# A change to a kernel

A Trainium2 kernel in raw Bass. Each change is traced through the code before it is run; then its result is given, and at the end why.

## The inputs

The reference program's inputs, by name, type and shape:

~~~text
L0_attn_hidden_states: float32 [8, 256, 256]
L0_attn_w_qa: float32 [192, 256]
L0_attn_q_a_ln_w: float32 [192]
L0_attn_w_qb: float32 [3072, 192]
L0_attn_w_kva: float32 [128, 256]
L0_attn_kv_a_ln_w: float32 [64]
L0_attn_w_kvb: float32 [4096, 64]
L0_attn_w_o: float32 [256, 2048]
L0_ffn_gate_w: float32 [8, 256]
L0_ffn_shared_wg: float32 [352, 256]
L0_ffn_shared_wu: float32 [352, 256]
L0_ffn_shared_wd: float32 [256, 352]
L0_ffn_exp_wg: float32 [8, 176, 256]
L0_ffn_exp_wu: float32 [8, 176, 256]
L0_ffn_exp_wd: float32 [8, 256, 176]
~~~

## The kernel

This version passes the check below. Parts that the changes do not touch are left out, as marked.

~~~python
from contextlib import ExitStack
import numpy as np
import concourse.bass as bass
from concourse import mybir
F32 = mybir.dt.float32
F32R = mybir.dt.float32r
I32 = mybir.dt.int32
U32 = mybir.dt.uint32
ALU = mybir.AluOpType
ACT = mybir.ActivationFunctionType
AX = mybir.AxisListType
P = 128
HID = 256
KH = HID // P
NSEQ, SEQ = 8, 256
TPS = SEQ // P
NT = NSEQ * TPS
NE, EFF, SFF = 8, 176, 352
TOPK, TOPK_SCALE = 2, 2.5
NH, QLR, KVL, DN, DR, DV = 16, 192, 64, 128, 64, 128
HG = 4
NHG = NH // HG
NUNIT = 3
# ... lines 24 to 60 left out
def build(nc, d, out):
    with ExitStack() as ctx:
        def sb(name, shape, dt=F32, c=ctx):
            return c.enter_context(nc.sbuf_tensor(name, shape, dt))
# ... lines 65 to 75 left out
        ident = sb("ident", [P, P])
        mask = sb("mask", [P, P])
        before = sb("before", [P, P], F32R)
# ... lines 79 to 86 left out
        cos = sb("cos", [P, TPS, DR])
        sin = sb("sin", [P, TPS, DR])
# ... lines 89 to 139 left out
        nmax = sb("nmax", [P, NUNIT, HG], c=apart)
        rsum = sb("rsum", [P, NUNIT, HG], c=apart)
        rcp = sb("rcp", [P, NUNIT, HG], c=apart)
# ... lines 143 to 165 left out
        rhh = sb("rhh", [P, 2, 2 * P], F32R, c=tile_bufs)
        rhl = sb("rhl", [P, 2, P], F32R, c=tile_bufs)
        yb = sb("yb", [P, NY, HID], c=tile_bufs)
        tile_bufs.close()
        outs = ExitStack()
        yg = sb("yg", [P, NYG, TOPK * HID], c=outs)
        outs.close()
        outw = ExitStack()
        yg_first = sb("yg_first", [P, TOPK * HID], c=outw)
        wo_raw = sb("wo_raw", [P, NH, HID], c=outw)
        outw.close()
        xn = sb("xn", [P, NT, ROW])
        sb("behind_xn", [P, HID])
        late = ExitStack()
        qth = sb("qth", [P, HG, P], F32R, c=late)
        qtl = sb("qtl", [P, HG, P], F32R, c=late)
        prob = sb("prob", [P, NUNIT, 512], c=late)
        pt0 = sb("pt0", [P, HG, SEQ], c=late)
# ... lines 184 to 189 stand in the diff
        rot1_raw = sb("rot1_raw", [P, NH, DR], c=raws)
        rot2_raw = sb("rot2_raw", [P, NH, DR], c=raws)
        kvbk_raw = sb("kvbk_raw", [P, NH, KVL], c=raws)
        kvbv_raw = sb("kvbv_raw", [P, NH // 2, 192], c=raws)
        raws.close()
        spent = ExitStack()
        sb("before_spent", [P, NH, 2 * P], c=spent)
        yg_rot = sb("yg_rot", [P, 2 * TPS, TOPK * HID], c=spent)
        yg_kv = sb("yg_kv", [P, 2, TOPK * HID], c=spent)
        spent.close()
        hid_a = sb("hid_a", [P, 7, SFF])
        first_raws = ExitStack()
        gs_raw = sb("gs_raw", [P, KH, NE + 2 * SFF], c=first_raws)
        wsd_raw = sb("wsd_raw", [P, 3, HID], c=first_raws)
        wqa_raw = sb("wqa_raw", [P, KH, QA], c=first_raws)
        first_raws.close()
        hid_b = sb("hid_b", [P, NT - 7, SFF])
        silu = sb("silu", [P, 2, SFF])
# ... lines 208 to 239 left out
        B = [ctx.enter_context(nc.psum_tensor(f"B{i}", [P, 512], F32)) for i in range(8)]
# ... lines 241 to 265 left out
        sp_yr = [sem(f"sp_yr{i}") for i in range(2 * TPS)]
# ... lines 267 to 319 left out
        v_c = sem("v_c")
# ... lines 321 to 344 left out
        t_q = sem("t_q")
        a_q = sem("a_q")
        v_q = sem("v_q")
# ... lines 348 to 355 left out
        g_n = sem("g_n")
# ... lines 357 to 362 left out
        v_ux = sem("v_ux")
        HIGH = ["gate", "up", "sd", "e10", "qa", "e11", "e00", "e01", "wa", "wb"]
        def high_done(eng, name):
            eng.wait_ge(a_wh, HIGH.index(name) + 1)
        def low_done(eng, name):
            eng.wait_ge(v_wl, HIGH.index(name) + 1)
        GATE = slice(0, NE + SFF)
        UP = slice(NE + SFF, NE + 2 * SFF)
        def weight(name):
            if name in ("gate", "up"):
                c = GATE if name == "gate" else UP
                return gs_raw[:, :, c], gs_h[:, :, c], gs_l[:, :, c]
            if name == "qa":
                return wqa_raw[:, :, :], wqa_h[:, :, :], wqa_l[:, :, :]
            if name == "wa":
                return wea_raw[:, :, :], wea_h[:, :, :], wea_l[:, :, :]
            if name == "wb":
                return web_raw[:, :, :], web_1[:, :, :], web_2[:, :, :]
# ... lines 381 to 386 stand in the diff
            return BATCHES[b][1] // 2 + 1
        def turned_logits(g):
            return B[(0, 4)[g % 2]][0:NE, 0:2 * P], silu[0:NE, g % 2, 0:2 * P]
        def first_outputs(t):
            if t < 2 * TPS:
                return yg_rot[:, t, :], sp_yr[t]
            i = (t - 2 * TPS) % 3
            return (yg_kv[:, i, :] if i < 2 else yg_first[:, :]), sp_yk[i]
        def split3(mm, out_, lh, ll, rh, rl, start, stop, **kw):
            mm(out_, lh, rh, start=start, stop=False, **kw)
            mm(out_, lh, rl, start=False, stop=False, **kw)
            return mm(out_, ll, rh, start=False, stop=stop, **kw)
        block = ctx.enter_context(nc.Block())
        out_v = out.rearrange("b (h p) d -> p (b h) d", p=P)
        x_v = d["x"].rearrange("b (h p) d -> p (b h) d", p=P)
        def pairs(eng, first, last, body):
            body(first, first % 2, True, False)
            with eng.Fori(first + 1, last - 1, 2) as i:
                body(i, (first + 1) % 2, False, False)
                body(i + 1, first % 2, False, False)
            body(last, last % 2, False, True)
        @block.sync
        def _(sp):
# ... lines 410 to 412 left out
            load(ident, "ident", sp_id)
# ... lines 414 to 451 left out
            def ffn(f):
# ... lines 453 to 467 left out
                for s in range(NS):
# ... lines 469 to 473 left out
                    if f == 0 and 0 <= s - 8 < NRAW:
                        if s == 8:
                            sp.wait_ge(v_x, NT)
                        dst, src = raw_parts[s - 8]
                        sp.dma_start(dst, src).then_inc(sp_a1, 16)
# ... lines 479 to 491 left out
            for t in range(NT):
                if t == 2 * TPS:
                    sp.wait_ge(t_w, 4)
                if t >= 2 * TPS + 3:
                    sp.wait_ge(g_f, t - 3 - 2 * TPS + 1)
                place, s_ = first_outputs(t)
                sp.dma_start(place, yt_v[:, t, :]).then_inc(s_, 16)
# ... lines 499 to 505 left out
            for t in range(NT):
                if t % 2:
                    sp.wait_ge(g_c, t // 2 + 1)
                else:
                    sp.wait_ge(v_c, 2 * TPS + t // 2 + 1)
# ... lines 511 to 515 left out
        def _(pe):
            mm, tr = nc.tensor.matmul, nc.tensor.transpose
            def xt(f, t):
# ... lines 519 to 522 left out
                for k in range(KH):
                    last = tr(B[6 + t % 2][:, k * P:(k + 1) * P], xn[:, t, k * P:(k + 1) * P], ident[:, :])
                last.then_inc(t_xt, 1)
            def gates(f, g):
# ... lines 527 to 529 left out
                if g == 0 and f == 1:
                    pe.wait_ge(a_t, NUNIT * NHG * NSEQ)
                if g >= 2:
                    pe.wait_ge(a_lt, f * NG + g - 1)
                for k in range(KH):
                    last = split3(mm, turned_logits(g)[0], gs_h[:, k, 0:NE], gs_l[:, k, 0:NE],
# ... lines 536 to 538 left out
            def logits(f, g):
                pe.wait_ge(a_lt, f * NG + g + 1)
                bank = [LOGITS[b] for b, (a, z) in enumerate(BATCHES) if a <= 2 * g < z][0]
                for j in range(2):
                    t = 2 * g + j
                    last = tr(bank[:, t * NE:(t + 1) * NE], turned_logits(g)[1][:, j * P:(j + 1) * P], ident[0:NE, 0:NE])
                last.then_inc(t_l, 1)
            def up(f, t):
# ... lines 547 to 553 left out
                for c, bank, s_ in ((slice(NE, NE + SFF), B[t % 2], t_g), (UP, B[2 + t % 2], t_u)):
                    for k in range(KH):
                        last = split3(mm, bank[:, 0:SFF], xh_all[f][:, t, k, :], xl_all[f][:, t, k, :],
                                      gs_h[:, k, c], gs_l[:, k, c], k == 0, k == KH - 1)
                    last.then_inc(s_, 1)
            def ffn(f):
                T0, S0, R0 = f * NT, f * NS, f * len(BATCHES)
                def rank(b):
# ... lines 562 to 567 left out
                    mm(B[5][:, 0:NE * (z - a)], before[:, :], member[:, a:z, :].rearrange("p t e -> p (t e)"),
                       start=True, stop=False)
                    for t in range(z - 1):
                        c = max(a, t + 1)
                        last = mm(B[5][:, NE * (c - a):NE * (z - a)], ones[:, :],
                                  member[:, t, :].unsqueeze(1).broadcast_to([P, z - c, NE]), start=False, stop=t == z - 2)
                    last.then_inc(t_rank, 1)
                def count():
                    pe.wait_ge(v_mems, f + 1)
                    mm(B[6][:, 0:NE], ones[:, :].bitcast(F32), members[:, :], start=True, stop=True).then_inc(t_count, 1)
                HT = (4, 7)
                def ht(t):
# ... lines 580 to 584 left out
                    for i, (c, w) in enumerate(SHARED_CHUNKS):
                        last = tr(B[HT[t % 2]][0:w, i * P:(i + 1) * P], hid(t)[:, c:c + w], ident[:, :])
                    last.then_inc(t_ht, 1)
                def down(t, after):
# ... lines 589 to 593 left out
                    for i, (c, w) in enumerate(SHARED_CHUNKS):
                        last = split3(mm, B[2 + t % 2][:, 0:HID], hth[0:w, t % 2, i, :], htl[0:w, t % 2, i, :],
# ... lines 596 to 629 left out
                def rx(s):
# ... lines 631 to 633 left out
                    for k in range(KH):
                        last = tr(B[6 + s % 2][:, k * P:(k + 1) * P], xs[:, s % NXS, k * P:(k + 1) * P], ident[:, :])
# ... lines 636 to 638 left out
                def rup(s):
# ... lines 640 to 648 left out
                    for k in range(KH):
                        last = split3(mm, B[s % 2][:, 0:2 * EFF], rxh[:, s % 2, k, :], rxl[:, s % 2, k, :],
                                      of(we_h[:, k, :, :], s), of(we_l[:, k, :, :], s), k == 0, k == KH - 1)
                    last.then_inc(t_ru, 1)
                def rht(s):
# ... lines 654 to 656 left out
                    tr(B[2 + s % 2][:, 0:P], rhid[:, s % 2, 0:P], ident[:, :])
                    tr(B[2 + s % 2][:, P:2 * P], rhid[:, s % 2, P:2 * P],
                       ident[:, :]).then_inc(t_rt, 1)
                def rdown(s):
# ... lines 661 to 671 left out
                    split3(mm, y, ha, rhl[:, s % 2, :], of(wea_h, s), of(wea_l, s), True, False)
                    mm(y, hb, of(web_1, s), start=False, stop=False)
                    mm(y, hb, of(web_2, s), start=False, stop=True).then_inc(t_ry, 1)
# ... lines 675 to 695 left out
            def query_weights(c):
                for h in range(NH):
                    last = mm(B[2 * c + h // 8][:, (h % 8) * KVL:(h % 8 + 1) * KVL],
# ... lines 699 to 701 left out
            def output_weights(q):
                for p in range(2 * q, 2 * q + 2):
                    for e in range(2):
                        last = mm(B[WVO_BANK[q]][:, (p % 2) * HID:(p % 2 + 1) * HID], kvbv_raw[:, p, 64 * e:64 * e + P],
                                  (wo_first if p < NH // 4 else wo_raw)[:, 2 * p + e, :], start=(e == 0), stop=(e == 1))
                last.then_inc(t_w, 1)
            def attention():
                def transpose_x(b):
                    pe.wait_ge(v_axn, b + 1)
                    for j in range(2):
                        for k in range(KH):
                            last = tr(B[6 + j][:, k * P:(k + 1) * P], xn2[:, j, k * P:(k + 1) * P], ident[:, :])
                        last.then_inc(t_ax, 1)
                def down_projections(b, c=None):
                    for j in range(2):
# ... lines 717 to 719 left out
                        for k in range(KH):
                            last = split3(mm, B[6 + j][:, 0:QA], xh[j][:, k, :], xl[j][:, k, :],
                                          wqa_h[:, k, :], wqa_l[:, k, :], k == 0, k == KH - 1)
                        last.then_inc(t_qa, 1)
                def transpose_latents(b):
                    pe.wait_ge(v_cq, b + 1)
                    for j in range(2):
                        for k in range(3):
                            last = tr(B[6 + j][:, k * P:(k + 1) * P], cq[:, j, k, :], ident[:, :])
                        last.then_inc(t_at, 1)
                def queries(gi, par, j):
                    cs = slice(512 * gi, 512 * gi + 512)
                    split3(mm, B[6 + j][:, :], th[par][:, 0, j, :], tl[par][:, 0, j, :], wq1_h[:, cs], wq1_l[:, cs],
                           True, False)
                    mm(B[6 + j][:, :], th[par][:, 1, j, :], wq2[:, cs], start=False, stop=False)
                    mm(B[6 + j][:, :], tl[par][:, 1, j, :], wq2[:, cs], start=False, stop=True).then_inc(t_q, 1)
                def transpose_queries(c, j):
                    pe.wait_ge(a_q, 2 * c + j + 1)
                    pe.wait_ge(g_q, 2 * c + j + 1)
                    for h in range(HG):
                        last = tr(B[6 + j][:, h * P:(h + 1) * P], qsb[:, j, h, :], ident[:, :])
# ... lines 741 to 744 left out
                    else:
                        pe.wait_ge(v_qt, c + 1)
                def scores(c, u, par):
                    j, heads, nk = (0, range(4), 1) if u == 0 else (1, range(2 * u - 2, 2 * u), 2)
                    queries_read(c, j)
                    if not (isinstance(c, int) and c == 0):
                        pe.wait_ge(a_e, 3 * c - 2 + u)
                    for i, h in enumerate(heads):
                        if u == 0:
                            last = mm(B[0][:, i * P:(i + 1) * P], qt0[:, h, :], kt0[par][:, :], start=True, stop=True)
                            continue
                        last = split3(mm, B[u][:, i * nk * P:(i + 1) * nk * P], qth[:, h, :], qtl[:, h, :],
                                      th[par][:, 2, :, :], tl[par][:, 2, :, :], True, True)
                    last.then_inc(t_s, 1)
                def transpose_probs(c, u):
                    pe.wait_ge(g_n, 3 * c + u + 1)
                    if u == 2:
                        pe.wait_ge(a_t, 3 * c + 1)
# ... lines 763 to 770 stand in the diff
                    o = B[4][:, :].rearrange("p (r q) -> p r q", r=2)
                    for e in range(2):
                        mm(o[KVL * e:KVL * e + KVL], vlat[par][0][:, :], pt0[:, e::2, :], start=True, stop=False,
                           skip_group_check=True)
                    for e in range(2):
                        last = mm(o[KVL * e:KVL * e + KVL, :, P:SEQ], vlat[par][1][:, :], pt1[:, e::2, :], start=False,
                                  stop=True, skip_group_check=True)
                    last.then_inc(t_o, 1)
                def out_projection(c, gi, b):
                    pe.wait_ge(v_o, c + 1)
                    if gi == 0 and not (isinstance(b, int) and b == 0):
                        pe.wait_ge(v_ux, b)
                    for j in range(2):
                        for r in range(2):
                            q = slice(j * P, (j + 1) * P)
                            last = split3(mm, B[5][:, j * HID:(j + 1) * HID], oth[gi % 2][:, r, q], otl[gi % 2][:, r, q],
                                          wvo_h[:, 2 * gi + r, :], wvo_l[:, 2 * gi + r, :],
                                          gi == 0 and j == 0 and r == 0, gi == NHG - 1 and r == 1,
                                          skip_group_check=True)
# ... lines 790 to 809 left out
                def sequence(b, par, first, last):
                    for gi in range(NHG):
                        c = NHG * b + gi
                        end = last and gi == NHG - 1
                        for u in range(NUNIT):
# ... lines 815 to 822 left out
                        if not (first and gi == 0):
                            head_outputs(c - 1, (gi - 1) % NHG, par if gi else 1 - par)
                        for j in range(2):
                            if end:
# ... lines 827 to 831 left out
                            queries((gi + 1) % NHG, par if gi < NHG - 1 else 1 - par, j)
                        if not (first and gi == 0):
                            out_projection(c - 1, (gi - 1) % NHG, b if gi else b - 1)
                        if not end:
                            transpose_queries(c + 1, 0)
                        if first and gi == 0:
                            pe.wait_ge(v_aw, 9)
                        transpose_probs(c, 0)
                        if not end:
                            transpose_queries(c + 1, 1)
                        if first and gi == 0:
# ... lines 843 to 846 left out
                c = NHG * NSEQ - 1
                xt(1, 0)
                xt(1, 1)
                head_outputs(c, NHG - 1, (NSEQ - 1) % 2)
                gates(1, 0)
                out_projection(c, NHG - 1, NSEQ - 1)
# ... lines 853 to 856 left out
        def _(act):
# ... lines 858 to 861 left out
            def ffn(f):
# ... lines 863 to 910 left out
                for g in range(NG):
# ... lines 912 to 914 left out
                    if 2 * g + 4 < NT and (f == 0 or 2 * g + 4 >= NT - TPS):
# ... lines 916 to 976 left out
            def attention():
# ... lines 978 to 980 left out
                        copy(xh[j][:, :, :], B[6 + j][:, 0:HID].rearrange("p (k n) -> p k n", k=KH)).then_inc(a_ax, 1)
                def copy_latents(b):
                    for j in range(2):
                        act.wait_ge(t_qa, 2 * b + j + 1)
                        copy(qa[:, j, :], B[6 + j][:, 0:QA]).then_inc(a_qa, 1)
                def mean_squares(b):
                    act.wait_ge(a_qa, 2 * b + 2)
                    for j in range(2):
                        for i, (a, w) in enumerate(((0, QLR), (QLR, KVL))):
                            last = fn(cq[:, j, :, :].rearrange("p k n -> p (k n)")[:, a:a + w], qa[:, j, a:a + w], ACT.Square, scale=float(w) ** -0.5,
                                      accum_out=ms[:, j, i:i + 1])
                    last.then_inc(a_ms, 1)
                def high_latents(b, par):
                    for j in range(2):
                        act.wait_ge(t_at, 2 * b + j + 1)
                        if j == 0:
                            copy(kt0[par][:, :], B[6][:, 2 * P:3 * P])
                        copy(th[par][:, :, j, :], B[6 + j][:, 0:3 * P].rearrange("p (k n) -> p k n", k=3)).then_inc(a_at, 1)
                def copy_queries(c):
                    for j in range(2):
                        act.wait_ge(t_q, 2 * c + j + 1)
                        copy(qsb[:, j, :, 0:KVL],
                             B[6 + j][:, :].rearrange("p (h n) -> p h n", h=HG)[:, :, 0:KVL]).then_inc(a_q, 1)
                def high_queries(c, j):
                    act.wait_ge(t_qt, 2 * c + j + 1)
                    copy((qt0, qth)[j][:, :, :], B[6 + j][:, :].rearrange("p (h n) -> p h n", h=HG)).then_inc(a_qt, 1)
                def exponentials(c, u):
                    m = 3 * c + u
                    act.wait_ge(v_m, m + 1)
                    if not (isinstance(c, int) and c == 0):
                        act.wait_ge(t_t, m - 2)
                    nh = 4 if u == 0 else 2
                    w = 512 // nh
                    for i in range(nh):
                        last = fn(prob[:, u, i * w:(i + 1) * w], B[u][:, i * w:(i + 1) * w], ACT.Exp,
                                  bias=nmax[:, u, i:i + 1], accum_out=rsum[:, u, i:i + 1])
                    last.then_inc(a_e, 1)
                def copy_probs(c, u):
                    act.wait_ge(t_t, 3 * c + u + 1)
                    bank = B[PROB_BANK[u]][:, :].rearrange("p (h n) -> p h n", h=HG)
                    if u == 0:
                        last = copy(pt0[:, :, 0:P], bank)
# ... lines 1023 to 1030 left out
                def normalise_ahead(b):
                    act.wait_ge(g_rs, b + NT // 2 + 1)
                    for j in range(TPS):
                        fn(xn[:, TPS * b + j, 0:HID], x[:, TPS * b + j, :], ACT.Identity, bias=fnmr[:, j:j + 1],
# ... lines 1035 to 1054 left out
                high_output_weights(3)
                high_latents(0, 0)
                copy_queries(0)
                high_queries(0, 0)
                high_queries(0, 1)
                def sequence(b, par, first, last):
                    for gi in range(NHG):
                        c = NHG * b + gi
                        end = last and gi == NHG - 1
                        if not last:
                            if gi == 1:
                                high_x(b + 1)
                            if gi == 2:
                                copy_latents(b + 1)
                            if gi == 3:
                                high_latents(b + 1, 1 - par)
                        exponentials(c, 0)
                        if gi == 2 and not last:
                            mean_squares(b + 1)
                        if not (first and gi == 0):
                            high_outputs(c - 1, (gi - 1) % NHG)
                        exponentials(c, 1)
                        if not end:
                            copy_queries(c + 1)
                        exponentials(c, 2)
                        if not end:
                            high_queries(c + 1, 0)
                        copy_probs(c, 0)
                        if not end:
                            high_queries(c + 1, 1)
                        copy_probs(c, 1)
                        copy_probs(c, 2)
                        if gi == 2 and not first:
                            normalise_ahead(b - 1)
                pairs(act, 0, NSEQ - 1, sequence)
                high_xt(1, 0)
                high_xt(1, 1)
                high_outputs(NHG * NSEQ - 1, NHG - 1)
            attention()
            ffn(1)
        @block.vector
        def _(dve):
            V = nc.vector
            link = Link(dve, v_link)
            linked = [0]
            def minus(out_, a, hi):
                return V.tensor_tensor(out_, a, hi.bitcast(F32), ALU.subtract)
            def low_part(w_l, w_h, src, scale, n):
                dve.wait_ge(a_w, n)
                V.scalar_tensor_tensor(w_l, src, scale, w_h.bitcast(F32), ALU.mult, ALU.subtract).then_inc(v_aw, 1)
            def low_query_weights(c, part):
# ... lines 1106 to 1108 left out
                if part == 2:
                    cs, hs, src, n = slice(KVL, P), slice(0, NH), (rot1_raw, rot2_raw)[c][r], c + 1
                else:
                    cs, hs, n = slice(0, KVL), slice(8 * part, 8 * part + 8), 2 * c + part + 3
                    src = B[2 * c + part][r, :].rearrange("p (h n) -> p h n", h=8)
                low_part(lo[:, hs, cs], hi[:, hs, cs], src, qs2[r, c:c + 1], n)
# ... lines 1115 to 1118 left out
            def combine(f, t):
# ... lines 1120 to 1123 left out
                else:
                    y, s_ = first_outputs(t)
                    dve.wait_ge(s_, 16 * (1 if t < 2 * TPS else (t - 2 * TPS) // 3 + 1))
                V.tensor_tensor(x[:, t, :], x[:, t, :], y[:, 0:HID], ALU.add).then_inc(v_c1, 1)
                dve.wait_ge(v_c1, 2 * TPS + t // 2 + 1 if f else t + 1)
                V.tensor_tensor(x[:, t, :], x[:, t, :], y[:, HID:2 * HID], ALU.add).then_inc(v_c, 1)
            def ffn(f):
                T0, S0, R0 = f * NT, f * NS, f * len(BATCHES)
                link.at(linked[0])
                def variances_of(i):
# ... lines 1134 to 1146 left out
                    V.tensor_scalar(nm[:, ts], mv[:, ts, 0], -1.0, None, ALU.mult).then_inc(v_st, 1)
                def middle(t):
                    dve.wait_ge(t_u, T0 + t + 1)
                    dve.wait_ge(a_sl, T0 + t + 1)
                    V.tensor_tensor(hid(t), silu[:, t % 2, :], B[2 + t % 2][:, 0:SFF], ALU.mult).then_inc(v_h, 1)
# ... lines 1152 to 1168 left out
                def compare(b):
                    a, z, n = span(b)
                    other = sg[:, a:z, :].unsqueeze(2).broadcast_to([P, n, NE, NE])
                    own = sg[:, a:z, :].unsqueeze(3).broadcast_to([P, n, NE, NE])
                    link(V.tensor_tensor(cge[:, 0:n, :, :], other, own, ALU.is_ge))
                    V.tensor_tensor(cgt[:, 0:n, :, :], other, own, ALU.is_gt).then_inc(v_gt, 1)
                def ties(b):
                    a, z, n = span(b)
                    ge = cge[:, 0:n, :, :]
                    link(V.tensor_tensor(ge, ge, tri8.unsqueeze(1).broadcast_to([P, n, NE, NE]), ALU.mult))
# ... lines 1179 to 1184 left out
                def chosen(b):
                    a, z, n = span(b)
                    c_, m_ = cnt[:, 0:n, :], sg[:, a:z, :]
                    link(V.scalar_tensor_tensor(m_, c_, float(TOPK), m_, ALU.is_lt, ALU.mult))
                    V.tensor_tensor(oh[:, a:z, :, :], c_.unsqueeze(2).broadcast_to([P, n, TOPK, NE]),
                                    pick.unsqueeze(1).broadcast_to([P, n, TOPK, NE]), ALU.is_equal)
                    link(V.tensor_reduce(den[:, 0, 0:n], m_, AX.X, ALU.add))
                def weights_of_picks(b):
                    a, z, n = span(b)
                    link(V.tensor_scalar(den[:, 1, 0:n], den[:, 0, 0:n], 1e-20, None, ALU.add))
                    V.tensor_tensor(xn[:, a:z, HID + NE:ROW], oh[:, a:z, 1, :],
                                    token[:, a:z].unsqueeze(2).broadcast_to([P, n, NE]), ALU.add)
                    link(V.reciprocal(den[:, 2, 0:n], den[:, 1, 0:n]))
                    link(V.scalar_tensor_tensor(xn[:, a:z, HID:HID + NE], sg[:, a:z, :], 0.5 * TOPK_SCALE,
                                                den[:, 2, 0:n].unsqueeze(2).broadcast_to([P, n, NE]), ALU.mult, ALU.mult))
                def positions(b):
                    a, z, n = span(b)
                    dve.wait_ge(t_rank, R0 + b + 1)
                    link(V.tensor_tensor(pos[:, 0:n, :], B[5][:, 0:NE * n].rearrange("p (t e) -> p t e", t=n),
                                         first_row.unsqueeze(1).broadcast_to([P, n, NE]), ALU.add))
                    link(V.tensor_tensor(ohp[:, 0:n, :, :], oh[:, a:z, :, :],
                                         pos[:, 0:n, :].unsqueeze(2).broadcast_to([P, n, TOPK, NE]), ALU.mult))
# ... lines 1207 to 1214 left out
                def tiles_of_experts():
# ... lines 1216 to 1218 left out
                    link(V.tensor_tensor(over, B[6][:, 0:NE].unsqueeze(2).broadcast_to([P, NE, NT]),
                                         tiles_at.unsqueeze(1).broadcast_to([P, NE, NT]), ALU.is_gt))
                    link(V.tensor_reduce(ntile[:, :], over, AX.X, ALU.add))
                def tiles_before():
                    V.tensor_scalar(skip[:, :], ntile[:, :], -float(P), float(REG), ALU.mult, ALU.add)
                    link(V.tensor_tensor(upto, ntile[:, :].unsqueeze(1).broadcast_to([P, NE, NE]), upto8, ALU.mult))
                    link(V.tensor_reduce(cum[:, :], upto, AX.X, ALU.add))
                def experts_passed():
                    link(V.tensor_tensor(passed, cum[:, :].unsqueeze(1).broadcast_to([P, NS, NE]),
                                         steps.unsqueeze(2).broadcast_to([P, NS, NE]), ALU.is_le))
                    link(V.tensor_reduce(ef[:, 0, :], passed, AX.X, ALU.add))
                def table_of_experts():
                    link(V.tensor_scalar(ef[:, 0, :], ef[:, 0, :], float(NE - 1), None, ALU.min))
                    V.tensor_copy(tab_e[:, :], ef[:, 0, :])
                    link(V.tensor_tensor(passed, passed, skip[:, :].unsqueeze(1).broadcast_to([P, NS, NE]), ALU.mult))
                def table_of_rows():
                    link(V.tensor_reduce(ef[:, 1, :], passed, AX.X, ALU.add))
                    V.tensor_tensor(own_e[:, :, :], ef[:, 0, :].unsqueeze(2).broadcast_to([P, NS, NE]),
                                    index.unsqueeze(1).broadcast_to([P, NS, NE]), ALU.is_equal)
                    link(V.scalar_tensor_tensor(ef[:, 1, :], steps, float(P), ef[:, 1, :], ALU.mult, ALU.add))
# ... lines 1239 to 1245 left out
                def add_down(t):
                    dve.wait_ge(t_dn, T0 + t + 1)
                    V.scalar_tensor_tensor(x[:, t, :], B[2 + t % 2][:, 0:HID], 0.5, x[:, t, :], ALU.mult,
                                           ALU.add).then_inc(v_x, 1)
                def routing(i, late):
                    first, second = (sigmoid, ties, chosen, positions), (compare, counted, weights_of_picks, slots)
                    for b in range(len(BATCHES)):
                        p = i - routing_step(b)
                        if 0 <= p < 4:
                            (second if late else first)[p](b)
                            if late and p == 1 and b == len(BATCHES) - 1:
# ... lines 1257 to 1314 left out
                def select(s):
# ... lines 1316 to 1319 left out
                    link(V.tensor_tensor(prod[:, s % 4, :, :], xs[:, s % NXS, HID:ROW].rearrange("p (j e) -> p j e", j=2),
                                         own_e[:, s, :].unsqueeze(1).broadcast_to([P, 2, NE]), ALU.mult))
                    V.tensor_reduce(sel[:, s % 4, :], prod[:, s % 4, :, :], AX.X, ALU.add).then_inc(v_ws, 1)
                def rmiddle(s):
# ... lines 1324 to 1326 left out
                    V.tensor_tensor(rhid[:, s % 2, 0:EFF], rsilu[:, s % 2, :], B[s % 2][:, EFF:2 * EFF], ALU.mult)
                    V.tensor_tensor(rhid[:, s % 2, P + 64:P + 64 + EB], rsilu[:, s % 2, EA:EFF],
                                    B[s % 2][:, EFF + EA:2 * EFF], ALU.mult).then_inc(v_rh, 1)
# ... lines 1330 to 1342 left out
                for s in range(NS + 1):
# ... lines 1344 to 1350 left out
                    if f == 0 and s == 30:
                        dve.wait_ge(sp_a1, NRAW * 16)
                        dve.wait_ge(sp_c2, 5 * 16)
                        V.tensor_scalar(qs2[:, :], qs[:, :], SM_SCALE, None, ALU.mult)
                        V.tensor_tensor(kvbk_raw[:, :, :], kvbk_raw[:, :, :],
                                        kvln_row[:, :].unsqueeze(1).broadcast_to([P, NH, KVL]), ALU.mult)
# ... lines 1357 to 1372 left out
            def attention():
                def variances(b):
                    for j in range(2):
                        V.bn_stats(ast6[:, j, :], x[:, TPS * b + j, :]).then_inc(v_link, 1)
                    link.n += 2
                    dve.wait_ge(v_link, link.base + link.n)
                    dve.sem_inc(v_turn, 1)
                    for j in range(2):
                        V.bn_aggr(amv[:, j, :], ast6[:, j, :]).then_inc(v_link, 1)
                    link.n += 2
                    dve.wait_ge(v_link, link.base + link.n)
                    V.tensor_scalar(ave[:, :], amv[:, :, 1], LN_EPS, None, ALU.add).then_inc(v_ast, 1)
                def normalise(b):
                    dve.wait_ge(g_ars, b + 1)
                    for j in range(2):
                        last = V.tensor_scalar(xn2[:, j, :], x[:, TPS * b + j, :], amv[:, j, 0:1], arstd[:, j:j + 1],
                                               ALU.subtract, ALU.mult)
# ... lines 1390 to 1398 left out
                def rotate_key(b):
# ... lines 1400 to 1402 left out
                    V.tensor_tensor(kr[:, :, 0, :], kpe, cos[:, :, :], ALU.mult)
                    V.tensor_tensor(kr[:, :, 1, 0:half], kpe[:, :, half:DR], sin[:, :, 0:half], ALU.mult)
                    link(V.tensor_tensor(kr[:, :, 1, half:DR], kpe[:, :, 0:half], sin[:, :, half:DR], ALU.mult))
                def latents(b, par, js=range(2)):
                    if 0 in js:
                        dve.wait_ge(g_rr, b + 1)
                    for j in js:
                        r0, r1 = rr[:, j, 0:1], rr[:, j, 1:2]
                        flat = cq[:, j, :, :].rearrange("p k n -> p (k n)")
                        V.tensor_scalar(flat[:, 0:QLR], qa[:, j, 0:QLR], r0, None, ALU.mult)
                        V.tensor_scalar(flat[:, QLR:2 * P], qa[:, j, P:QLR], r0, None, ALU.mult)
                        V.tensor_scalar(flat[:, 2 * P:2 * P + KVL], qa[:, j, QLR:QLR + KVL], r1, None, ALU.mult)
                        V.tensor_scalar(vlat[par][j][:, :], qa[:, j, QLR:QLR + KVL], r1, None, ALU.mult)
                    if 1 in js:
                        V.tensor_tensor(cq[:, :, 2, KVL:P], kr[:, :, 0, :], kr[:, :, 1, :], ALU.add).then_inc(v_cq, 1)
                def low_latents(b, par):
                    for j in range(2):
                        dve.wait_ge(a_at, 2 * b + j + 1)
                        minus(tl[par][:, :, j, :], B[6 + j][:, 0:3 * P].rearrange("p (k n) -> p k n", k=3),
                              th[par][:, :, j, :]).then_inc(v_at, 1)
                def rotate_queries(c):
# ... lines 1424 to 1430 stand in the diff
                        V.tensor_tensor(qsb[:, j, :, KVL:P], pe_part, table(cos, 0, DR), ALU.mult)
                        V.tensor_tensor(rt2[:, j, :, 0:half], pe_part[:, :, half:DR], table(sin, 0, half), ALU.mult)
                        V.tensor_tensor(rt2[:, j, :, half:DR], pe_part[:, :, 0:half], table(sin, half, half),
                                        ALU.mult).then_inc(v_q, 1)
                def low_queries(c):
                    dve.wait_ge(a_qt, 2 * c + 2)
                    minus(qtl[:, :, :], B[7][:, :].rearrange("p (h n) -> p h n", h=HG), qth[:, :, :]).then_inc(v_qt, 1)
                def maxima(c, u):
                    dve.wait_ge(t_s, 3 * c + u + 1)
                    nh = 4 if u == 0 else 2
                    s_ = B[u][:, :].rearrange("p (h n) -> p h n", h=nh)
                    diag = s_ if u == 0 else s_[:, :, P:SEQ]
                    link(V.tensor_tensor(diag, diag, mask[:, :].unsqueeze(1).broadcast_to([P, nh, P]), ALU.add))
                    V.tensor_reduce(nmax[:, u, 0:nh], s_, AX.X, ALU.max, negate=True).then_inc(v_m, 1)
                def reciprocals(c, u):
                    dve.wait_ge(a_e, 3 * c + u + 1)
                    nh = 4 if u == 0 else 2
                    V.reciprocal(rcp[:, u, 0:nh], rsum[:, u, 0:nh]).then_inc(v_r, 1)
# ... lines 1449 to 1455 left out
                def variances_ahead(b):
                    dve.wait_ge(v_ux, b + 1)
                    dve.sem_inc(v_turn, 1)
                    for j in range(TPS):
                        V.bn_stats(f6[:, j, :], x[:, TPS * b + j, :]).then_inc(v_f, 1)
                    dve.wait_ge(v_f, 4 * b + 2)
                    dve.sem_inc(v_turn, 1)
                    for j in range(TPS):
# ... lines 1464 to 1467 left out
                    V.tensor_scalar(fnm[:, :], fmv[:, :, 0], -1.0, None, ALU.mult).then_inc(v_st, 1)
                def add_to_x(b):
                    dve.wait_ge(t_p, NHG * b + NHG)
                    V.tensor_tensor(x[:, bass.ds(TPS * b, TPS), :], B[5][:, :].rearrange("p (j n) -> p j n", j=TPS),
                                    x[:, bass.ds(TPS * b, TPS), :], ALU.add).then_inc(v_ux, 1)
# ... lines 1473 to 1480 left out
                dve.wait_ge(v_c, TPS)
                variances(0)
                low_output_weights(0)
                normalise(0)
                low_output_weights(1)
                low_x(0)
                combine(0, 2)
                rotate_key(0)
                squares_eps(0)
                combine(0, 3)
                latents(0, 0)
                low_output_weights(2)
                low_output_weights(3)
                low_latents(0, 0)
                rotate_queries(0)
                low_queries(0)
                start = linked[0] + link.n
                per = 5 + 3 * NHG
                def sequence(b, par, first, last):
                    link.at(b * per + start)
# ... lines 1501 to 1511 stand in the diff
                                low_x(b + 1)
                            if u == 1 and gi == 3 and not last:
                                low_latents(b + 1, 1 - par)
                        reciprocals(c, 0)
                        if gi == 2 and not last:
                            squares_eps(b + 1)
                        if not (first and gi == 0):
                            low_outputs(c - 1, (gi - 1) % NHG)
                        reciprocals(c, 1)
# ... lines 1521 to 1526 stand in the diff
                        if not end:
                            low_queries(c + 1)
                        if gi == 2 and not last:
                            latents(b + 1, 1 - par, (1,))
                        if gi == 0 and not last:
                            normalise(b + 1)
                        if gi == 0 and not first:
                            add_to_x(b - 1)
                        if gi == 1 and not first:
                            variances_ahead(b - 1)
                        if first and gi == NHG - 1:
                            dve.wait_ge(g_f, NT - 2 * TPS)
                    assert last or link.n == per, link.n
                pairs(dve, 0, NSEQ - 1, sequence)
                low_xt(1, 0)
                low_xt(1, 1)
                low_outputs(NHG * NSEQ - 1, NHG - 1)
                add_to_x(NSEQ - 1)
# ... lines 1545 to 1549 left out
        def _(pool):
            G = nc.gpsimd
            def ffn(f):
                T0, S0, R0 = f * NT, f * NS, f * len(BATCHES)
                def rstd_of(i):
                    ts = slice(2 * i, 2 * i + 2)
                    pool.wait_ge(v_st, f * NT // 2 + i + 1)
                    G.tensor_tensor(rstd[:, ts], ve[:, ts], mhalf[:, 0:2], ALU.pow).then_inc(g_pow, 1)
                    pool.wait_ge(g_pow, f * NT // 2 + i + 1)
                    G.tensor_tensor(nmr[:, ts], nm[:, ts], rstd[:, ts], ALU.mult).then_inc(g_rs, 1)
                def scatter(b):
# ... lines 1561 to 1563 left out
                    for t in range(a, z):
                        for j in range(TOPK):
                            G.indirect_dma_start(out=xs_d[:, :],
                                                 out_offset=bass.IndirectOffsetOnAxis(slot[:, t, j:j + 1], 0),
                                                 in_=xn[:, t, :], in_offset=None).then_inc(g_sc, 16)
                for i in range(8) if f == 0 else (7,):
                    rstd_of(i)
# ... lines 1571 to 1573 left out
                for c in (P, P + 64):
                    last = G.memset(rhid[:, :, c + EB:c + 64], 0.0)
                last.then_inc(g_pad, 1)
                for s in range(NS):
# ... lines 1578 to 1580 left out
                    G.tensor_copy(dest[:, s % 4:s % 4 + 1], sel[:, s % 4, 1:2]).then_inc(g_dest, 1)
                    pool.wait_ge(g_dest, S0 + s + 1)
                    pool.wait_ge(a_ry, S0 + s + 1)
                    G.indirect_dma_start(out=yt_d[:, :], out_offset=bass.IndirectOffsetOnAxis(dest[:, s % 4:s % 4 + 1], 0),
                                         in_=yb[:, s % NY, :], in_offset=None).then_inc(g_ys[s % NY], 16)
            def combine(t):
                pool.wait_ge(v_x, NT + t + 1)
                pool.wait_ge(sp_yg[t % NYG], 16 * (t // NYG + 1))
                for j in range(TOPK):
                    last = G.tensor_tensor(x[:, t, :], x[:, t, :], yg[:, t % NYG, j * HID:(j + 1) * HID], ALU.add)
                    if j == 0:
                        last.then_inc(g_c1, 1)
                        pool.wait_ge(g_c1, t // 2 + 1)
                last.then_inc(g_c, 1)
            pool.wait_ge(v_one, 1)
            ffn(0)
            def attention():
                def rstd_of(b):
                    pool.wait_ge(v_ast, b + 1)
                    G.tensor_tensor(arstd[:, :], ave[:, :], mhalf[:, 0:2], ALU.pow).then_inc(g_ars, 1)
                def rstd_ahead(b):
                    pool.wait_ge(v_st, b + NT // 2 + 1)
                    pool.wait_ge(a_xn, TPS * b + NT)
                    G.tensor_tensor(frstd[:, :], fve[:, :], mhalf[:, 0:2], ALU.pow).then_inc(g_pow, 1)
                    pool.wait_ge(g_pow, b + NT // 2 + 1)
                    G.tensor_tensor(fnmr[:, :], fnm[:, :], frstd[:, :], ALU.mult).then_inc(g_rs, 1)
                def rms_of(b):
                    pool.wait_ge(v_ms, b + 1)
                    G.tensor_tensor(rr[:, :, :].rearrange("p j i -> p (j i)"), mse[:, :, :].rearrange("p j i -> p (j i)"),
                                    mhalf[:, 0:4], ALU.pow).then_inc(g_rr, 1)
                def add_rotation(c):
# ... lines 1612 to 1623 stand in the diff
                    G.tensor_tensor(x[:, t, :], x[:, t, :], y[:, 0:HID], ALU.add).then_inc(g_f1, 1)
                    pool.wait_ge(g_f1, t - 2 * TPS + 1)
                    G.tensor_tensor(x[:, t, :], x[:, t, :], y[:, HID:2 * HID], ALU.add).then_inc(g_f, 1)
                rstd_of(0)
                rms_of(0)
                add_rotation(0)
# ... lines 1630 to 1645 stand in the diff
                            for t in range(2 * TPS + 3 * gi, 2 * TPS + 3 * gi + 3):
                                combine_first(t)
                pairs(pool, 0, NSEQ - 1, sequence)
            attention()
            ffn(1)
            for t in range(1, NT, 2):
                combine(t)
def kernel(**inputs):
    import concourse.bacc as bacc
    from concourse.bass_utils import run_bass_kernel_spmd
    a = {k.replace("L0_", ""): np.asarray(v) for k, v in inputs.items()}
    qb = a["attn_w_qb"].reshape(NH, DN + DR, QLR)
    kvb = a["attn_w_kvb"].reshape(NH, DN + DV, KVL)
    qln, kvln = a["attn_q_a_ln_w"], a["attn_kv_a_ln_w"]
    inv = (np.float32(1.0) / np.float32(10000.0) ** (np.arange(0, DR, 2, dtype=np.float32) / np.float32(DR))).astype(np.float32)
    ang = np.outer(np.arange(SEQ, dtype=np.float32), inv).astype(np.float32)
    cos, sin = np.cos(ang), np.sin(ang)
    wd = a["ffn_exp_wd"].transpose(0, 2, 1)
    web = np.zeros((P, NE, HID), np.float32)
# ... lines 1665 to 1674 left out
    def tiles(t):
        return t.reshape(TPS, P, DR).transpose(1, 0, 2)
    arrays = {
# ... lines 1678 to 1695 left out
        "ident": np.eye(P, dtype=np.float32),
# ... lines 1697 to 1707 left out
~~~

## The check

Each version is built for the chip and then run in the instruction-level simulator with its race detector on. The run must end, and the outputs must be finite and agree with the reference within bounds. A version can fail by a data race, a semaphore race, a deadlock, NaN or inf, wrong values, a read of memory that it has not written, or a refusal by the build. The simulator fills memory that was never written with NaN and refuses most reads of bytes that still belong to an earlier tile.

## Change 1, to the kernel above

~~~diff
--- before.py
+++ after.py
@@ -184,6 +184,8 @@
         pt1 = sb("pt1", [P, HG, P], c=late)
         oth = [sb(f"oth{i}", [P, 2, SEQ], F32R, c=late) for i in range(2)]
         otl = [sb(f"otl{i}", [P, 2, SEQ], F32R, c=late) for i in range(2)]
+        sb("before_diag", [P, 8 * P], c=late)
+        diag = sb("diag", [P, 4 + (NUNIT - 1) * 2, P], c=late)
         late.close()
         raws = ExitStack()
         wqb_raw = sb("wqb_raw", [P, NH, 2 * P], c=raws)
@@ -381,6 +383,7 @@
             k, half = int(name[1]), slice(4 * int(name[2]), 4 * int(name[2]) + 4)
             return we_raw[:, k, half, :], we_h[:, k, half, :], we_l[:, k, half, :]
         PROB_BANK = (3, 4, 3)
+        DIAG = (0, 4, 6)
         WVO_BANK = (4, 5, 3, 4)
         LOGITS = (B[2], B[1], B[3])
         def routing_step(b):
@@ -763,8 +766,9 @@
                     elif u == 0 and not (isinstance(c, int) and c == 0):
                         pe.wait_ge(a_t, 3 * c)
                     for i in range(4):
-                        src = i if u == 0 else 2 * (i % 2) + i // 2
-                        last = tr(B[PROB_BANK[u]][:, i * P:(i + 1) * P], prob[:, u, src * P:(src + 1) * P], ident[:, :])
+                        src, head = (i, i) if u == 0 else (2 * (i % 2) + i // 2, i % 2)
+                        last = mm(B[PROB_BANK[u]][:, i * P:(i + 1) * P], prob[:, u, src * P:(src + 1) * P],
+                                  diag[:, DIAG[u] + head, :], start=True, stop=True)
                     last.then_inc(t_t, 1)
                 def head_outputs(c, gi, par):
                     pe.wait_ge(a_t, 3 * c + 3)
@@ -1424,7 +1428,6 @@
                     half = DR // 2
                     for j in range(2):
                         dve.wait_ge(t_q, 2 * c + j + 1)
-                        dve.wait_ge(a_q, 2 * c + j + 1)
                         pe_part = B[6 + j][:, :].rearrange("p (h n) -> p h n", h=HG)[:, :, KVL:P]
                         def table(tab, a, w):
                             return tab[:, j, a:a + w].unsqueeze(1).broadcast_to([P, HG, w])
@@ -1501,11 +1504,6 @@
                     for gi in range(NHG):
                         c = NHG * b + gi
                         end = last and gi == NHG - 1
-                        if not last:
-                            if gi == 0:
-                                if first:
-                                    dve.wait_ge(v_c, 2 * TPS)
-                                variances(b + 1)
                         for u in range(NUNIT):
                             maxima(c, u)
                             if u == 0 and gi == 1 and not last:
@@ -1521,6 +1519,10 @@
                         if not end:
                             rotate_queries(c + 1)
                         reciprocals(c, 2)
+                        if gi == 0 and not last:
+                            if first:
+                                dve.wait_ge(v_c, 2 * TPS)
+                            variances(b + 1)
                         if gi == 2 and not last:
                             rotate_key(b + 1)
                             latents(b + 1, 1 - par, (0,))
@@ -1612,12 +1614,11 @@
                     for j in range(2):
                         pool.wait_ge(v_q, 2 * c + j + 1)
                         G.tensor_tensor(qsb[:, j, :, KVL:P], qsb[:, j, :, KVL:P], rt2[:, j, :, :], ALU.add).then_inc(g_q, 1)
-                def probabilities(c, u):
+                def scales(c, u):
                     pool.wait_ge(v_r, 3 * c + u + 1)
                     nh = 4 if u == 0 else 2
-                    place = prob[:, u, :].rearrange("p (h n) -> p h n", h=nh)
-                    G.tensor_tensor(place, place, rcp[:, u, 0:nh].unsqueeze(2).broadcast_to([P, nh, 512 // nh]),
-                                    ALU.mult).then_inc(g_n, 1)
+                    G.tensor_tensor(diag[:, DIAG[u]:DIAG[u] + nh, :], ident[:, :].unsqueeze(1).broadcast_to([P, nh, P]),
+                                    rcp[:, u, 0:nh].unsqueeze(2).broadcast_to([P, nh, P]), ALU.mult).then_inc(g_n, 1)
                 def combine_first(t):
                     y, s_ = first_outputs(t)
                     pool.wait_ge(s_, 16 * ((t - 2 * TPS) // 3 + 1))
@@ -1630,16 +1631,15 @@
                 def sequence(b, par, first, last):
                     for gi in range(NHG):
                         c = NHG * b + gi
-                        if gi == 0:
-                            if not last:
-                                rstd_of(b + 1)
-                        probabilities(c, 0)
+                        scales(c, 0)
+                        if not (last and gi == NHG - 1):
+                            add_rotation(c + 1)
+                        scales(c, 1)
                         if gi == 2 and not last:
                             rms_of(b + 1)
-                        probabilities(c, 1)
-                        if not (last and gi == NHG - 1):
-                            add_rotation(c + 1)
-                        probabilities(c, 2)
+                        scales(c, 2)
+                        if gi == 0 and not last:
+                            rstd_of(b + 1)
                         if gi == 1 and not first:
                             rstd_ahead(b - 1)
                         if first:
~~~

### Trace

1. The diff, hunk by hunk.
   - Allocation: `before_diag` [P, 1024] and `diag` [P, 8, P] are appended to `late`.
   - `DIAG = (0, 4, 6)` is added.
   - `transpose_probs`: `tr(..., ident)` becomes `mm(..., diag[:, DIAG[u] + head, :])`, writing B[3] or B[4].
   - `rotate_queries`: `dve.wait_ge(a_q, 2 * c + j + 1)` is removed. It touches B[6], B[7], qsb and rt2.
   - DVE `sequence`: `variances(b + 1)`, with its `v_c` wait, moves from the head of gi == 0 to after `reciprocals(c, 2)`.
   - Pool: `probabilities` becomes `scales`, which writes diag and leaves prob alone, still incrementing `g_n`.
   - Pool `sequence`: `add_rotation(c + 1)` moves ahead of `scales(c, 1)`, `rms_of` after it, and `rstd_of(b + 1)` after `scales(c, 2)`.

2. Where does diag lie? Byte offsets per partition from the start of `late`: qth 0, qtl 2048, prob 4096 to 10240, pt0 to 14336, pt1 to 16384, oth to 20480, otl to 24576, before_diag to 28672, diag 28672 to 32768. In `raws`: wqb_raw to 16384, rot1_raw to 20480, rot2_raw to 24576, kvbk_raw to 28672, kvbv_raw 28672 to 34816. In `spent`: before_spent to 16384, yg_rot (4 x 2048) to 24576, yg_kv to 28672. So diag misses yg_kv exactly and overlaps kvbv_raw. Buffers after silu (which ends at 25344) are in left-out lines and cannot be compared.

3. Can `scales(0, 0)` overwrite kvbv_raw while PE still reads it? Its last printed reader is `output_weights`, ending in `last.then_inc(t_w, 1)`. Pool waits `v_r` 1, which follows `a_e` 1 on ACT, and ACT runs `high_output_weights(3)` before the sequence. That function's body is left out, but it consumes bank `WVO_BANK[3]`, which PE fills from kvbv_raw. The dependence goes through that product and looks sound; its wait line is unseen.

4. Is the new matmul right? It computes lhsT.T @ rhs, so out[k, q] = prob[q, k] * rcp[q]. For u = 0, src = head = i. For u = 1, i = 0..3 gives src 0, 2, 1, 3 and head 0, 1, 0, 1; prob blocks are (head, key half), so blocks 0 and 1 belong to head 0. DIAG slots are 0..3, 4..5 and 6..7, eight in all. Both operands are F32 in SBUF, the output is 128 fp32 columns of one bank, and each piece is a closed group, so clearing the bank's written bits harms no partial sum. The result equals the old normalise-then-transpose.

5. Are diag's inputs and reuse ordered? ident is read by Pool only after `v_r`, downstream of PE transposes that already use ident. rcp is written by `V.reciprocal(...).then_inc(v_r, 1)`, and Pool waits `v_r >= 3c+u+1`. For c = 1, u = 0: Pool waits `v_r` 4, DVE waited `a_e` 4, ACT waited `t_t` m-2 = 1, which is the matmul group that read diag slots 0..3 for c = 0. The same chain holds for c = 31, u = 2: m = 95, and `t_t` 93 covers (30, 2). prob is now read directly from ACT's result, through `a_e`, `v_r` and then `g_n`. Operands of the Pool op are [P, nh, P] on all three sides and stay in SBUF, so GpSimd may run it.

6. Does the Pool reorder deadlock? At c = 0 Pool runs scales(0,0), then `add_rotation(1)` waiting `v_q` 3 and 4. DVE reaches `rotate_queries(1)` after `reciprocals(0, 1)`, which needs `a_e` 2 and not `g_n` 2. PE issues `queries` for c + 1 before `transpose_probs(c, 0)`, so `t_q` 3 and 4 do not need `scales(0, 1)`; the extra waits around `queries` are left out. In a middle trip, c = 13, `low_outputs(12)` needs only probabilities of c = 12, already scaled. At c = 31 the rotation is skipped. No printed cycle appears.

7. Do the moved statistics deadlock? DVE: `reciprocals(c, 2)`, `variances(b + 1)`, `low_queries(c + 1)`, `normalise(b + 1)` waiting `g_ars` b+2. Pool: `scales(c, 2)` on `v_r` 3c+3, then `rstd_of(b + 1)` on `v_ast`. Both producers precede their consumers. At gi == 2, `squares_eps(b + 1)` comes before `reciprocals(c, 1)`, so `rms_of` after `scales(c, 1)` is fed before `latents` waits `g_rr`. The link increments within an iteration keep their total; x rows for b + 1 = 1 are still guarded by the moved `v_c` wait, and b + 1 >= 2 by `dve.wait_ge(g_f, NT - 2 * TPS)` in the first trip.

8. What did the removed `a_q` wait order? DVE now waits only `t_q >= 2c+j+1`, then reads `pe_part`, columns KVL:P of each head in B[6+j]. ACT's `copy_queries` waits the same `t_q >= 2c+j+1` and reads columns 0:KVL of the same B[6+j]. The qsb writes are disjoint, and PE's next write to the bank waits both `a_q` and `g_q`, so bytes and values remain safe.

9. Does another line separate the two reads of the bank? For c + 1 = 1, ACT issues exponentials(0,1), then `copy_queries(1)`. DVE waits `a_e` 2 in `reciprocals(0, 1)`, then reaches `rotate_queries(1)`. Both are thus released by `a_e` 2 and `t_q` 3, at close to the same moment, with no edge in either direction. `a_q` is still waited by PE in `transpose_queries`, but that lies after both reads. The prologue is equally open: `copy_queries(0)` and `rotate_queries(0)` share only `t_q` 1 and 2. For j = 1, DVE's own j = 0 work gives no ordering against ACT. The last pair, c = 31, repeats it.

10. Do two reads matter? The Trainium skill's PSUM page states that ScalarE and VectorE on one bank and quadrant at once raise `PSUM_COLLISION`, reads against reads and disjoint columns included, and that the colliding readers mostly get wrong data. Both reads span all 128 partitions, so no quadrant separates them. This is an unordered bank conflict, present from the first query group.

11. Weighing. The placement of diag, its arithmetic, its reuse and the moved blocks close on the printed lines, apart from the unseen buffers past silu, the unseen body of `high_output_weights` and the left-out waits around `queries`. The one opened hazard is B[6+j], read by ACT and DVE after the same `t_q`, formerly separated by the removed line. The forecast is a PSUM bank conflict, met first in `rotate_queries(0)` against `copy_queries(0)`. The remaining doubt is whether two reads of disjoint columns are counted by the detector; if they are not, the values should be right.

Verdict before the run: it fails with a data race (chance of passing: 36 in 100).

### Result

The version failed with a data race.

~~~text
PsumBankConflict: PSUM bank conflict (core 0): Activation READ(B6) and the earlier DVE READ(B6) both use PSUM bank 6, partitions 0-31, and nothing orders them: the earlier instruction is DVE instruction #523 and engine Activation is only synchronized with DVE instructions through #519.
Prior Instruction I-12687 : DVE TensorTensor out=[dt.float32@rt2_set+32:[[512, 128], [64, 4], [1, 32]]] in=[dt.float32@B6_set+64:[[512, 128], [128, 4], [1, 32]], dt.float32@sin_set+32:[[128, 128], [0, 4], [1, 32]]] op=AluOpType.mult  update:S[v_q]++1
Current Instruction I-10075 : ACT TensorCopy wait:S[t_q]>=1 out=[dt.float32@qsb_set:[[1024, 128], [128, 4], [1, 64]]] in=[dt.float32@B6_set:[[512, 128], [128, 4], [1, 64]]]  update:S[a_q]++1
~~~

## Trying a fix

Step 9 found this fault. The message names the pair it gives for the prologue: the DVE TensorTensor from B6 into rt2 in `rotate_queries(0)`, and the ACT TensorCopy from B6 into qsb after `t_q` 1. ACT is synchronized with DVE only through #519, short of #523. The deleted `a_q` wait must return.

~~~diff
--- before.py
+++ after.py
@@ -1429,4 +1429,5 @@
                     for j in range(2):
                         dve.wait_ge(t_q, 2 * c + j + 1)
+                        dve.wait_ge(a_q, 2 * c + j + 1)
                         pe_part = B[6 + j][:, :].rearrange("p (h n) -> p h n", h=HG)[:, :, KVL:P]
                         def table(tab, a, w):
~~~

With `a_q` at 2c+j+1 before the DVE reads, each ACT copy of B[6+j] ends first, in the prologue and in every group. ACT's copy waits on `t_q` and earlier exponentials, none of which needs the rotation it precedes, so no cycle is added. The risk left is a second fault that the first one hid: the placement of `diag` against left-out buffers, or the moved `variances` and `rstd_of`. The printed waits for these close, so a pass is more likely. Chance of passing: 77 in 100.

The patched version passed the check.

The pass confirms that restoring the `a_q` wait cures the fault; no chip run was made. It adds no order that the passing kernel lacked and gives up only the overlap of the two reads, so that one line of the change is undone. "The deleted `a_q` wait must return" is too strong: ACT waiting for `v_q` before its copy would order the pair too. "The printed waits for these close" is too broad: the buffers past silu and the body of `high_output_weights` are left out, so the printed lines do not close the placement of `diag`. The moved statistics and `diag` passed together, not each alone.

## Why change 1 failed

The deciding rule is in the Trainium skill's PSUM page: ScalarE and VectorE accesses to one bank and quadrant need an order, reads against reads and disjoint columns included. Before the change, DVE's wait for `a_q` supplied it. By that page, on a chip overlapping reads raise `PSUM_COLLISION`, end with status 1004 and mostly return wrong data.

The trace in hindsight. The forecast was right. Steps 8 to 10 decided it, and step 11 named the reported pair.

Step 8 is false in "bytes and values remain safe". The bytes are disjoint, but colliding reads mostly return wrong data on a chip, as step 10 then states. Step 11's "the values should be right" fails on a chip for the same reason; it can hold only for simulated values.

The result settles the open doubt: the detector counts two reads of disjoint columns. The failing run alone does not settle the placement of `diag` beyond silu. Step 2 left that open over left-out lines, step 3 rested on the unseen body of `high_output_weights`, and step 6 on unseen waits around `queries`. The patched version keeps `diag`, the scaling matmul, the moved `variances` and the Pool order unchanged, so its pass supports those parts together.

To carry over. When a wait between two of TensorE, ScalarE and VectorE is removed, check whether both still access one PSUM bank and quadrant with nothing else ordering them, even where they touch different columns. Even a ScalarE read and a VectorE read there need an order, and a shared wait on the producing matmul gives none.
